# A change to a kernel

A Trainium2 kernel in raw Bass. Each change is traced through the code before it is run; then its result is given, and at the end why.

## The inputs

The reference program's inputs, by name, type and shape:

~~~text
x: float32 [4, 512, 256]
fside_16xSxS_0: float32 [16, 512, 512]
cond_64: float32 [4, 64]
mask_BxS_bk0: bool [4, 512]
mask_BxS_bf1: bool [4, 512]
L0_cond_g_in: float32 [256]
L0_cond_null_attn_bias: float32 [16]
L0_cond_Wq: float32 [256, 1024]
L0_cond_Wkv: float32 [256, 128]
L0_cond_Wo: float32 [1024, 256]
L0_cond_g_out: float32 [256]
L0_ffn_weight: float32 [256, 256]
L1_cond_g_norm: float32 [256]
L1_cond_Wq: float32 [256, 1024]
L1_cond_Wkv: float32 [256, 128]
L1_cond_q_scale: float32 [64]
L1_cond_k_scale: float32 [64]
L1_cond_null_attn_bias: float32 [16]
L1_cond_w0: float32 [1, 256]
L1_cond_b0: float32 [256]
L1_cond_g0: float32 [256]
L1_cond_w1: float32 [256, 256]
L1_cond_b1: float32 [256]
L1_cond_g1: float32 [256]
L1_cond_w2: float32 [256, 16]
L1_cond_b2: float32 [16]
L1_cond_Wout: float32 [1024, 256]
L1_cond_g_out: float32 [256]
L1_ffn_w_router: float32 [256, 8]
L1_ffn_w1: float32 [8, 256, 1024]
L1_ffn_w2: float32 [8, 1024, 256]
L1_ffn_bias: float32 [1, 1, 256]
L2_cond_wt: float32 [8, 256]
L2_cond_wg: float32 [8, 64]
L2_cond_w_gate: float32 [8, 256, 128]
L2_cond_w_up: float32 [8, 256, 128]
L2_cond_w_down: float32 [8, 128, 256]
L2_cond_sw_gate: float32 [256, 256]
L2_cond_sw_up: float32 [256, 256]
L2_cond_sw_down: float32 [256, 256]
L2_ffn_Wr: float32 [256, 8]
L2_ffn_W1: float32 [8, 256, 1024]
L2_ffn_W2: float32 [8, 1024, 256]
L3_cond_g_norm: float32 [256]
L3_cond_Wq: float32 [256, 1024]
L3_cond_Wkv: float32 [256, 128]
L3_cond_q_scale: float32 [64]
L3_cond_k_scale: float32 [64]
L3_cond_null_attn_bias: float32 [16]
L3_cond_w0: float32 [1, 256]
L3_cond_b0: float32 [256]
L3_cond_g0: float32 [256]
L3_cond_w1: float32 [256, 256]
L3_cond_b1: float32 [256]
L3_cond_g1: float32 [256]
L3_cond_w2: float32 [256, 16]
L3_cond_b2: float32 [16]
L3_cond_Wout: float32 [1024, 256]
L3_cond_g_out: float32 [256]
L3_ffn_gate_w: float32 [8, 256]
L3_ffn_w1: float32 [8, 256, 512]
L3_ffn_w2: float32 [8, 512, 256]
L3_ffn_w3: float32 [8, 256, 512]
~~~

## The kernel

This version passes the check below. Parts that the changes do not touch are left out, as marked.

~~~python
from contextlib import ExitStack, contextmanager
import concourse.bass as bass
from concourse import mybir
F32 = mybir.dt.float32
BF16 = mybir.dt.bfloat16
I32 = mybir.dt.int32
U8 = mybir.dt.uint8
ALU = mybir.AluOpType
ACT = mybir.ActivationFunctionType
AX = mybir.AxisListType
ds = bass.ds
P = 128
B, S, D = 4, 512, 256
T = B * S
NT = T // P
QT = S // P
KD = D // P
H, DH = 16, 64
# ... lines 19 to 23 left out
class Memory:
# ... lines 25 to 31 left out
        for semaphore in Memory.cleared:
# ... lines 33 to 36 left out
    def sb(self, name, shape, dt=F32):
        return self.stack.enter_context(self.nc.sbuf_tensor(f"{self.prefix}_{name}", shape, dt))
    def ps(self, name, shape, dt=F32):
        return self.stack.enter_context(self.nc.psum_tensor(f"{self.prefix}_{name}", shape, dt))
    def sem(self, name):
        self.semaphores.append(self.nc.alloc_semaphore(name=f"{self.prefix}_{name}"))
        return self.semaphores[-1]
    def start_at_one(self, *semaphores):
        for semaphore in semaphores:
# ... lines 46 to 49 left out
        semaphore, value = kept.get(name) or (self.nc.alloc_semaphore(name=name), 0)
# ... lines 51 to 62 left out
def inverse_root(pool, c, value, op, constant, summed, n, ready):
    pool.tensor_scalar(value, value, constant, None, op).then_inc(summed, 1)
    pool.wait_ge(summed, n)
    pool.tensor_tensor(value, value, c.minus_half[0:value.shape[0], 0:1].to_broadcast(list(value.shape)), ALU.pow).then_inc(ready, 1)
# ... lines 67 to 69 left out
def make_constants(nc, c, x):
    with ExitStack() as stack:
        m = Memory(nc, stack, "const")
        filled = m.sem("filled")
        done = m.sem("done")
# ... lines 75 to 79 left out
        def _(pool):
            pool.memset(c.ident[:], 0.0).then_inc(filled, 1)
            pool.memset(c.before[:], 1.0).then_inc(filled, 1)
            pool.memset(c.ones_b[:], 1.0).then_inc(done, 1)
# ... lines 84 to 91 left out
def relative_bias(nc, c, layers):
    with ExitStack() as stack:
        m = Memory(nc, stack, "rel")
        J = range(len(layers))
# ... lines 96 to 105 left out
        o_ps = [h_ps[j][0:H, 0:S // D, :].rearrange("p t d -> p (t d)") for j in J]
        loaded = [m.sem(f"loaded{j}") for j in J]
        rev_stored = [m.sem(f"rev_stored{j}") for j in J]
        names = "dist_made link mv_ready rooting rstd_ready pre_ready act_ready t_ready t_copied h_ready o_ready row_ready".split()
        (dist_made, link_s, mv_ready, rooting, rstd_ready, pre_ready, act_ready, t_ready, t_copied, h_ready, o_ready, row_ready) = (m.sem(x) for x in names)
        block = stack.enter_context(nc.Block())
        N = len(layers)
        @block.sync
        def _(sp):
# ... lines 115 to 120 left out
            for j, (_, rev) in enumerate(layers):
                sp.wait_ge(row_ready, N + j + 1)
# ... lines 123 to 126 left out
        def _(pool):
            pool.iota(dist_i[:], pattern=[[-P, QT]], base=S - 1, channel_multiplier=-1).then_inc(dist_made, 1)
            for n in range(2):
                for j in J:
                    pool.wait_ge(mv_ready, QT * (N * n + j + 1))
                    inverse_root(pool, c, mv[j][:, :, 1], ALU.add, EPS, rooting, N * n + j + 1, rstd_ready)
        @block.vector
        def _(dve):
# ... lines 135 to 146 left out
            def normalise(n, j, g):
                dve.wait_ge(rstd_ready, N * n + j + 1)
                for t in range(QT):
                    nc.vector.tensor_scalar(hid[j][:, t, :], hid[j][:, t, :], mv[j][:, t, 0:1], mv[j][:, t, 1:2],
                                            ALU.subtract, ALU.mult).then_inc(link_s, 1)
                linked[0] += QT
                dve.wait_ge(link_s, linked[0])
                nc.vector.tensor_tensor(hid[j][:], hid[j][:], g[:].unsqueeze(1).to_broadcast([P, QT, D]), ALU.mult).then_inc(pre_ready, 1)
            def copy_turned(n, j):
                dve.wait_ge(t_ready, N * n + j + 1)
# ... lines 157 to 160 left out
            for j in J:
                nc.vector.memset(out_row[j][:, S:REV], NEG).then_inc(row_ready, 1)
            for j in J:
                dve.wait_ge(loaded[j], 16 * 8)
                for t in range(QT):
                    nc.vector.scalar_tensor_tensor(out=hid[j][:, t, :], in0=w0[j][:], scalar=dist[:, t:t + 1], in1=b0[j][:],
                                                   op0=ALU.mult, op1=ALU.add).then_inc(link_s, 1)
# ... lines 168 to 183 left out
            for j in J:
                dve.wait_ge(o_ready, j + 1)
                nc.vector.tensor_scalar(out_row[j][:, 0:S], o_ps[j], b2[j][:, 0:1], None, ALU.add).then_inc(row_ready, 1)
        @block.scalar
        def _(a):
            for n in range(2):
                for j in J:
                    a.wait_ge(pre_ready, N * n + j + 1)
# ... lines 192 to 195 left out
        def _(pe):
            for n in range(2):
                for j in J:
                    pe.wait_ge(act_ready, N * n + j + 1)
# ... lines 200 to 205 left out
                for j in J:
                    pe.wait_ge(t_copied, KD * (N * n + j + 1))
# ... lines 208 to 219 left out
def attention_inputs(nc, c, l, w, cond, mask, stack, block):
# ... lines 221 to 238 left out
    q_ps = [m.ps(f"q_ps{n}", [P, 2, S]) for n in range(2)]
    qt_ps = m.ps("qt_ps", [P, HP, P])
    names = "loaded cleared link xn_ready xt_ready xt_copied kv_ready kv_read kdup_ready kt_ready kt_copied wn_ready".split()
    (loaded, cleared, link_s, xn_ready, xt_ready, xt_copied, kv_ready, kv_read, kdup_ready, kt_ready, kt_copied, wn_ready) = (m.sem(s) for s in names)
    names = "mv_ready rooting rstd_ready null_summed null_floored null_root k_summed k_floored k_root q_summed q_floored q_root".split()
    (mv_ready, rooting, rstd_ready, null_summed, null_floored, null_root, k_summed, k_floored, k_root, q_summed, q_floored, q_root) = (m.sem(s) for s in names)
    names = "q_ready q_copied q_squared q_kept qt_ready qt_copied_a qt_copied_v nsn_scaled nsn_ready".split()
    (q_ready, q_copied, q_squared, q_kept, qt_ready, qt_copied_a, qt_copied_v, nsn_scaled, nsn_ready) = (m.sem(s) for s in names)
# ... lines 247 to 249 left out
    def _(sp):
# ... lines 251 to 255 left out
        sp.dma_start(wkv[:, :, 0:2 * DH], w["Wkv"].rearrange("(k p) n -> p k n", p=P)).then_inc(loaded, 16)
        sp.dma_start(wq[:], w["Wq"].rearrange("(k p) n -> p k n", p=P)).then_inc(loaded, 16)
        for n in range(2):
            sp.dma_start(mask_w[DH * n:DH * n + 1, :], mask.rearrange("b s -> (b s)").rearrange("(a n) -> a n", a=1)).then_inc(loaded, 16)
        sp.dma_start(null_bias[:], row(w["null_attn_bias"])).then_inc(loaded, 16)
    def nulls_of(b, n):
        return c.nsn[:, b, n, :]
    @block.gpsimd
    def _(pool):
        pool.memset(c.kmask[:], 0.0).then_inc(cleared, 1)
        for b in range(B):
            pool.wait_ge(mv_ready, QT * (b + 1))
            inverse_root(pool, c, mv[:, b, :, 1], ALU.add, EPS, rooting, b + 1, rstd_ready)
# ... lines 269 to 272 left out
        for b in range(B):
            if cosine:
                for j in range(QT):
# ... lines 276 to 283 left out
                    pool.tensor_tensor(nulls_of(b, j), nulls_of(b, j), qn[:, t, :], ALU.mult).then_inc(nsn_scaled, 1)
                    pool.wait_ge(nsn_scaled, t + 1)
                    pool.tensor_tensor(nulls_of(b, j), nulls_of(b, j), null_bias[:], ALU.subtract).then_inc(nsn_ready, 1)
            else:
                pool.wait_ge(kv_read, 3 * (b + 1))
                for j in range(QT):
                    pool.tensor_tensor(nulls_of(b, j), nulls_of(b, j), null_bias[:], ALU.subtract).then_inc(nsn_ready, 1)
        pool.wait_ge(nsn_ready, NT)
    @block.vector
    def _(dve):
# ... lines 294 to 298 left out
        def null_and_mask():
            dve.wait_ge(loaded, 16 * n_loads)
            if cosine:
                nc.vector.tensor_tensor(nsq[:], null_k[:], null_k[:], ALU.mult).then_inc(link_s, 1)
                nc.vector.scalar_tensor_tensor(out=ks[:], in0=qs[:], scalar=8.0, in1=ks[:], op0=ALU.mult, op1=ALU.mult).then_inc(link_s, 1)
                linked[0] += 2
                dve.wait_ge(link_s, linked[0])
                nc.vector.tensor_reduce(nn[:], nsq[:], AX.X, ALU.add).then_inc(null_summed, 1)
            dve.wait_ge(cleared, 1)
            for n in range(2):
                at = slice(DH * n, DH * n + 1)
                link(nc.vector.tensor_scalar(c.kmask[at, :, :], mask_u[at, :].rearrange("a (b s) -> a b s", b=B), 1.0, -NEG,
                                             ALU.subtract, ALU.mult))
            if cosine:
                dve.wait_ge(null_root, 1)
                link(nc.vector.scalar_tensor_tensor(out=null_k[:], in0=null_k[:], scalar=nn[:, 0:1], in1=ks[:], op0=ALU.mult, op1=ALU.mult))
            flat = wq[:].rearrange("p k (h d) -> p (k h) d", d=DH)
            pair = null_k[:].unsqueeze(1).to_broadcast([P, H, DH])
            for k in range(KD):
                link(nc.vector.scalar_tensor_tensor(out=sq[k][:], in0=flat[:, H * k:H * (k + 1), :], scalar=-1.0 if cosine else -DH ** -0.5, in1=pair,
                                                    op0=ALU.mult, op1=ALU.mult))
                nc.vector.tensor_reduce(wkv[:, k, 2 * DH:], sq[k][:], AX.X, ALU.add).then_inc(wn_ready, 1)
# ... lines 321 to 329 left out
        def normalise(b):
            dve.wait_ge(rstd_ready, b + 1)
            for t in range(QT):
                nc.vector.tensor_scalar(xn[:, QT * b + t, :], c.x[:, QT * b + t, :], mv[:, b, t, 0:1], mv[:, b, t, 1:2],
                                        ALU.subtract, ALU.mult).then_inc(xn_ready, 1)
        def square_keys(b):
            dve.wait_ge(kv_read, 3 * (b + 1))
            link(nc.vector.tensor_tensor(ksq[:], kf[:, b, :, :], kf[:, b, :, :], ALU.mult))
            nc.vector.tensor_reduce(kn[:, b, :], ksq[:], AX.X, ALU.add).then_inc(k_summed, 1)
            dve.wait_ge(k_summed, b + 1)
        def keys(b):
            dve.wait_ge(kv_read, 3 * (b + 1))
            if cosine:
                dve.wait_ge(k_root, b + 1)
                link(nc.vector.tensor_tensor(kf[:, b, :, :], kf[:, b, :, :], kn[:, b, :].unsqueeze(2).to_broadcast([P, QT, DH]), ALU.mult))
            if b >= 2:
                dve.wait_ge(kt_ready, b - 1)
            for n in range(2):
                if cosine:
                    nc.vector.tensor_tensor(kdup[b % 2][:, :, n, :], kf[:, b, :, :], ks[:].unsqueeze(1).to_broadcast([P, QT, DH]), ALU.mult).then_inc(kdup_ready, 1)
                else:
                    nc.vector.tensor_scalar(kdup[b % 2][:, :, n, :], kf[:, b, :, :], DH ** -0.5, None, ALU.mult).then_inc(kdup_ready, 1)
        def sum_q(t):
            dve.wait_ge(q_squared, t + 1)
            nc.vector.tensor_reduce(qn[:, t, :], sq[t % 2][:], AX.X, ALU.add).then_inc(q_summed, 1)
        def keep_q(t):
            dve.wait_ge(q_copied, t + 1)
            dve.wait_ge(q_root, t + 1)
            nc.vector.tensor_tensor(q_sb[t % 4][:], q_sb[t % 4][:], qn[:, t, :].unsqueeze(2).to_broadcast([P, H, DH]), ALU.mult).then_inc(q_kept, 1)
        def take_qt(n):
            b, i = wide_q[n]
            dve.wait_ge(q_ready, n + 1)
            nc.vector.tensor_copy(c.qt[:, i, S * b:S * (b + 1)], q_ps[n // 2 % 2][:, n % 2, :]).then_inc(qt_copied_v, 1)
        statistics(0)
        statistics(1)
        normalise(0)
        statistics(2)
        statistics(3)
        normalise(1)
        null_and_mask()
        for b in range(B):
            if cosine:
                for j in range(QT):
# ... lines 373 to 378 left out
                    if j == 2:
                        keys(b)
                        if b + 2 < B:
                            normalise(b + 2)
            else:
                for i in range(HP):
                    if i == 4:
                        keys(b)
                        if b + 2 < B:
                            normalise(b + 2)
# ... lines 389 to 395 left out
    def _(a):
        def take_xt(b):
            a.wait_ge(xt_ready, b + 1)
            for k in range(KD):
                nc.scalar.activation(c.xt[:, k, S * b:S * (b + 1)], x_ps[:, k, :], ACT.Copy, scale=g[:, k:k + 1]).then_inc(xt_copied, 1)
        def take_kv(b):
            a.wait_ge(kv_ready, b + 1)
            kv = x_ps[:].rearrange("p k s -> p (k s)").rearrange("p (k s) -> p k s", k=KD)[:, :, 0:2 * NULLS].rearrange("p k (t n) -> p k t n", n=NULLS)
            nc.scalar.activation(kf[:, b, :, :].rearrange("p (k t) d -> p k t d", k=KD), kv[:, :, :, 0:DH], ACT.Copy).then_inc(kv_read, 1)
            nc.scalar.activation(c.v[:, QT * b:QT * (b + 1), :].rearrange("p (k t) d -> p k t d", k=KD), kv[:, :, :, DH:2 * DH], ACT.Copy).then_inc(kv_read, 1)
            nc.scalar.activation(c.nsn[:, b, :, :].rearrange("p (k t) d -> p k t d", k=KD), kv[:, :, :, 2 * DH:], ACT.Copy).then_inc(kv_read, 1)
        def take_kt(b):
            a.wait_ge(kt_ready, b + 1)
            nc.scalar.activation(c.kt[:, b, :], x_ps[:, 0, :], ACT.Copy).then_inc(kt_copied, 1)
        def take_q(t):
# ... lines 411 to 414 left out
            nc.scalar.activation(q_sb[t % 4][:].rearrange("p h d -> p (h d)"), flat, ACT.Copy).then_inc(q_copied, 1)
# ... lines 416 to 420 left out
        def turned_q(t):
            a.wait_ge(qt_ready, t + 1)
            nc.scalar.activation(c.qt[:, :, P * t:P * (t + 1)], qt_ps[:], ACT.Copy).then_inc(qt_copied_a, 1)
        def take_qt(n):
            b, i = wide_q[n]
            a.wait_ge(q_ready, n + 1)
            nc.scalar.activation(c.qt[:, i, S * b:S * (b + 1)], q_ps[n // 2 % 2][:, n % 2, :], ACT.Copy).then_inc(qt_copied_a, 1)
# ... lines 428 to 458 left out
    def _(pe):
        def turn_x(b):
# ... lines 461 to 463 left out
            for k in range(KD):
                for t in range(QT):
                    last = nc.tensor.transpose(x_ps[:, k, t * P:(t + 1) * P], xn[:, QT * b + t, k * P:(k + 1) * P], c.ident[:])
            last.then_inc(xt_ready, 1)
        def project_kv(b):
# ... lines 469 to 471 left out
            for t in range(QT):
                tok = slice(S * b + t * P, S * b + (t + 1) * P)
                for k in range(KD):
                    last = nc.tensor.matmul(x_ps[:, t // 2, NULLS * (t % 2):NULLS * (t % 2 + 1)], c.xt[:, k, tok], wkv[:, k, :], start=(k == 0), stop=(k == KD - 1))
            last.then_inc(kv_ready, 1)
        def turn_k(b):
# ... lines 478 to 481 left out
            for t in range(QT):
                last = nc.tensor.transpose(x_ps[:, 0, t * P:(t + 1) * P], kdup[b % 2][:, t, :, :].rearrange("p n d -> p (n d)"), c.ident[:])
            last.then_inc(kt_ready, 1)
        def project_q(t):
# ... lines 486 to 488 left out
            for n in range(2):
                for k in range(KD):
                    last = nc.tensor.matmul(q_ps[t % 2][:, n, :], c.xt[:, k, P * t:P * (t + 1)], wq[:, k, S * n:S * (n + 1)], start=(k == 0), stop=(k == KD - 1))
            last.then_inc(q_ready, 1)
        def turn_q(t):
            pe.wait_ge(q_kept, t + 1)
            if t:
                pe.wait_ge(qt_copied_a, t)
            for i in range(HP):
                last = nc.tensor.transpose(qt_ps[:, i, :], q_sb[t % 4][:, 2 * i:2 * i + 2, :].rearrange("p h d -> p (h d)"), c.ident[:])
            last.then_inc(qt_ready, 1)
        def project_qt(n):
            b, i = wide_q[n]
            if n >= 4:
                pe.wait_ge(qt_copied_v if n % 2 else qt_copied_a, n // 2 - 1)
            for k in range(KD):
                last = nc.tensor.matmul(q_ps[n // 2 % 2][:, n % 2, :], wq[:, k, P * i:P * (i + 1)], c.xt[:, k, S * b:S * (b + 1)], start=(k == 0), stop=(k == KD - 1))
            last.then_inc(q_ready, 1)
        pe.wait_ge(loaded, 16 * n_loads)
        turn_x(0)
        for b in range(B):
            pe.wait_ge(xt_copied, KD * (b + 1))
            if cosine:
                for j in range(QT):
                    t = QT * b + j
                    project_q(t)
                    if j == 0:
                        project_kv(b)
                    if j == 2 and b + 1 < B:
                        turn_x(b + 1)
                    if j == 3:
                        turn_k(b)
                    if t >= 2:
                        turn_q(t - 2)
            else:
                for i in range(HP):
                    project_qt(HP * b + i)
                    if i == 1:
                        project_kv(b)
                    if i == 4 and b + 1 < B:
                        turn_x(b + 1)
                    if i == 7:
                        turn_k(b)
        if cosine:
            for t in (NT - 2, NT - 1):
                turn_q(t)
def rounds(engine, n, one):
    one(0, True, False)
    with engine.Fori(1, n - 1) as i:
        one(i, False, False)
    one(n - 1, False, True)
def counted(engine, value):
    return value if isinstance(value, int) else engine.to_reg(value)
def attention(nc, c, l, bias_of, causal_select):
    cosine = l != 0
    ORDER = (0, 3, 1, 2)
# ... lines 545 to 583 stand in the diff
        def _(sp):
            if cosine:
                sp.wait_ge(c.bands_stored, 32)
            for i in range(HP):
                if i >= 2:
                    sp.wait_ge(s_read, 2 * ROUND * (i - 1))
                if cosine:
                    for hh in range(2):
                        sp.dma_start(bias[i % 2][hh][:], bias_of(i, hh)).then_inc(bias_loaded[i % 2][0], 16)
                else:
                    for q in ORDER:
                        for hh in range(2):
                            sp.dma_start(bias[i % 2][hh][q][:], bias_of(i, hh, q)).then_inc(bias_loaded[i % 2][q], 16)
        @block.gpsimd
        def _(pool):
            def select(i, q):
                if causal_select:
                    pool.wait_ge(bias_loaded[i % 2][q], 32 * (i // 2 + 1))
                    for hh in range(2):
# ... lines 603 to 625 stand in the diff
                i, q, b = steps[p]
                n = P * (q + 1)
                if p % B == 0:
                    if causal_select:
                        dve.wait_ge(bias_ready, 2 * (p // B + 1))
                    elif p % ROUND == 0:
                        dve.wait_ge(bias_loaded[i % 2][0], 32 * (i // 2 + 1))
# ... lines 633 to 667 stand in the diff
                i, q, b = steps[p]
                n = P * (q + 1)
# ... lines 670 to 701 stand in the diff
                i, q, b = steps[p]
                n = P * (q + 1)
# ... lines 704 to 737 stand in the diff
                    for hh in range(2):
                        last = nc.tensor.matmul(o_ps[DH * hh:DH * (hh + 1), b, :], c.v[:, QT * b + kb, :],
                                                pt[p % 4][:, P * ((q + 1) * hh + kb):P * ((q + 1) * hh + kb + 1)], start=(kb == 0), stop=(kb == q))
                last.then_inc(pv_done, 1)
            scores(0)
            scores(1)
# ... lines 744 to 755 stand in the diff
    g = m.sb("g", [P, D])
    null_v = m.sb("null_v", [P, 1])
    null_cols = m.sb("null_cols", [P, HP, H])
    null_w = m.sb("null_w", [H, D])
    pn_t = m.sb("pn_t", [H, 2, S])
    yn = m.sb("yn", [P, 2, QT, D])
    stats, mv = m.sb("stats", [P, QT, 6]), m.sb("mv", [P, QT, 2])
    y_ps = [m.ps(f"y_ps{n}", [P, QT, D]) for n in range(2)]
    two_banks = m.ps("two_banks", [P, KD, S])
    pn_ps, nw_ps = two_banks[:, 0, :], two_banks[:, 1, 0:D]
    loaded, cleared, cols_ready, nw_ready, nw_copied = (m.sem(x) for x in ("loaded", "cleared", "cols_ready", "nw_ready", "nw_copied"))
    pn_ready, pn_copied, y_ready, yn_ready, h_ready, link_s = (m.sem(x) for x in ("pn_ready", "pn_copied", "y_ready", "yn_ready", "h_ready", "link"))
    mv_ready, rooting, rstd_ready = m.sem("mv_ready"), m.sem("rooting"), m.sem("rstd_ready")
    @block.sync
    def _(sp):
        sp.dma_start(wo[:], w_out.rearrange("(c p) n -> p c n", p=P)).then_inc(loaded, 16)
        sp.dma_start(g[:], row(g_out)).then_inc(loaded, 16)
        for n in range(2):
            sp.dma_start(null_v[DH * n:DH * (n + 1), :], cond[1:2, :].rearrange("a d -> d a")).then_inc(loaded, 16)
        for dst, src, semaphore in later:
            sp.dma_start(dst, src).then_inc(semaphore, 16)
    @block.gpsimd
    def _(pool):
        pool.memset(null_cols[:], 0.0).then_inc(cleared, 1)
        pool.wait_ge(loaded, 64)
        for b in range(B):
            pool.wait_ge(mv_ready, QT * (b + 1))
            inverse_root(pool, c, mv[:, :, 1], ALU.add, EPS, rooting, b + 1, rstd_ready)
            pool.wait_ge(yn_ready, QT * (b + 1))
            pool.tensor_tensor(c.h[:, QT * b:QT * (b + 1), :], yn[:, b % 2, :, :], g[:].unsqueeze(1).to_broadcast([P, QT, D]),
                               ALU.mult).then_inc(h_ready, 1)
        pool.wait_ge(h_ready, B)
    @block.scalar
    def _(a):
        a.wait_ge(nw_ready, 1)
        nc.scalar.activation(null_w[:], nw_ps[0:H, :], ACT.Copy).then_inc(nw_copied, 1)
        for b in range(B):
            a.wait_ge(pn_ready, b + 1)
            if b >= 2:
                a.wait_ge(y_ready, b - 1)
            nc.scalar.activation(pn_t[:, b % 2, :], pn_ps[0:H, :], ACT.Copy).then_inc(pn_copied, 1)
    @block.vector
    def _(dve):
        linked = [0]
        def link(ins):
            linked[0] += 1
            ins.then_inc(link_s, 1)
            dve.wait_ge(link_s, linked[0])
        dve.wait_ge(loaded, 64)
        dve.wait_ge(cleared, 1)
        flat = null_cols[:].rearrange("p c h -> p (c h)")
        for n in range(2):
            rows = slice(DH * n, DH * (n + 1))
            nc.vector.tensor_copy(flat[rows, n:n + (H + 2) * (HP - 1) + 1:H + 2], null_v[rows, :].to_broadcast([DH, HP])).then_inc(cols_ready, 1)
        for b in range(B):
# ... lines 811 to 820 left out
            for t in range(QT):
                nc.vector.tensor_scalar(yn[:, b % 2, t, :], y_ps[b % 2][:, t, :], mv[:, t, 0:1], mv[:, t, 1:2],
                                        ALU.subtract, ALU.mult).then_inc(yn_ready, 1)
    @block.tensor
    def _(pe):
# ... lines 826 to 830 left out
        for b in range(B):
            if b >= 1:
                pe.wait_ge(pn_copied, b)
            for q in range(QT):
                last = nc.tensor.transpose(pn_ps[0:H, P * q:P * (q + 1)], c.p_null[:, b, q, :], c.ident[:])
# ... lines 836 to 841 left out
            for q in range(QT):
                for p in range(HP):
                    nc.tensor.matmul(y_ps[b % 2][:, q, :], c.out_t[:, p, S * b + P * q:S * b + P * (q + 1)], wo[:, p, :],
# ... lines 845 to 848 left out
class TernaryLinear:
    def __init__(self, nc, c, weight, stack):
# ... lines 851 to 853 left out
        self.part, self.scale = m.sb("part", [P, 1]), m.sb("scale", [P, 1])
        self.h_t = m.sb("h_t", [P, 2, KD, S])
        self.s_ps = m.ps("s_ps", [P, 1])
        names = "loaded part_ready sum_ready w_ready wt_ready wt_copied ht_ready ht_copied y_ready x_ready link".split()
        (self.loaded, self.part_ready, self.sum_ready, self.w_ready, self.wt_ready, self.wt_copied, self.ht_ready, self.ht_copied,
         self.y_ready, self.x_ready, self.link_s) = (m.sem(x) for x in names)
    def prepare(self, block):
        nc, c, w, part, scale = self.nc, self.c, self.w, self.part, self.scale
# ... lines 862 to 866 left out
        def _(dve):
# ... lines 868 to 873 left out
            nc.vector.tensor_reduce(part[:], w[:], AX.XY, ALU.add, apply_absolute_value=True).then_inc(self.part_ready, 1)
            dve.wait_ge(self.sum_ready, 1)
            link(nc.vector.tensor_scalar(scale[:], self.s_ps[:], 1.0 / (D * D), EPS, ALU.mult, ALU.max))
            link(nc.vector.reciprocal(part[:], scale[:]))
            link(nc.vector.tensor_scalar(w[:], w[:], part[:, 0:1], ROUND, ALU.mult, ALU.add))
            link(nc.vector.tensor_scalar(w[:], w[:], ROUND, -1.0, ALU.subtract, ALU.max))
            nc.vector.tensor_scalar(w[:], w[:], 1.0, None, ALU.min).then_inc(self.w_ready, 1)
        @block.tensor
        def _(pe):
            pe.wait_ge(self.part_ready, 1)
            nc.tensor.matmul(self.s_ps[:], c.ones_f[:], part[:], start=True, stop=True).then_inc(self.sum_ready, 1)
    def apply(self, block, h_ready, h_ps, y_ps, y_read):
        nc, c, w, w_t, h_t = self.nc, self.c, self.w, self.w_t, self.h_t
        @block.vector
        def _(dve):
            for b in range(B):
                dve.wait_ge(self.y_ready, b + 1)
                nc.vector.scalar_tensor_tensor(out=c.x[:, QT * b:QT * (b + 1), :], in0=y_ps[b % 2][:], scalar=self.scale[:, 0:1],
                                               in1=c.x[:, QT * b:QT * (b + 1), :], op0=ALU.mult, op1=ALU.add).then_inc(self.x_ready, 1)
            dve.wait_ge(self.x_ready, B)
        @block.scalar
        def _(a):
            a.wait_ge(self.wt_ready, 1)
            for k in range(KD):
                nc.scalar.activation(w_t[:, k, :], h_ps[:, k, 0:D], ACT.Copy).then_inc(self.wt_copied, 1)
            for b in range(B):
# ... lines 900 to 902 left out
                for k in range(KD):
                    nc.scalar.activation(h_t[:, b % 2, k, :], h_ps[:, k, :], ACT.Copy).then_inc(self.ht_copied, 1)
        @block.tensor
        def _(pe):
            pe.wait_ge(self.w_ready, 1)
            for k in range(KD):
                for o in range(KD):
                    last = nc.tensor.transpose(h_ps[:, k, P * o:P * (o + 1)], w[:, o, P * k:P * (k + 1)], c.ident[:])
            last.then_inc(self.wt_ready, 1)
            pe.wait_ge(self.wt_copied, KD)
            for b in range(B):
# ... lines 914 to 916 left out
                for k in range(KD):
                    for t in range(QT):
                        last = nc.tensor.transpose(h_ps[:, k, P * t:P * (t + 1)], c.h[:, QT * b + t, P * k:P * (k + 1)], c.ident[:])
# ... lines 920 to 932 left out
def shared(nc, stack):
    c = Shared()
    m = Memory(nc, stack, "all")
    c.ident, c.ones_f, c.minus_half = m.sb("ident", [P, P]), m.sb("ones_f", [P, P]), m.sb("minus_half", [P, 1])
    c.before, c.ones_b = m.sb("before", [P, P], BF16), m.sb("ones_b", [P, P], BF16)
# ... lines 938 to 940 left out
    c.x_loaded, c.bands_stored, c.rows_cleared = m.sem("x_loaded"), m.sem("bands_stored"), m.sem("rows_cleared")
    return c
def attention_memory(nc, stack, c, l):
    m = Memory(nc, stack, f"mem{l}")
    c.kt = m.sb("kt", [P, B, S])
    c.v = m.sb("v", [P, NT, DH])
    c.kmask = m.sb("kmask", [P, B, S], BF16)
    c.nsn, c.p_null = m.sb("nsn", [P, B, QT, H]), m.sb("p_null", [P, B, QT, H])
    c.qt = m.sb("qt", [P, HP, T])
    c.out_t = c.qt
def band_bias(band):
    def bias_of(i, hh):
        return band[i * 2 + hh, :, :]
# ... lines 954 to 960 left out
def route(nc, c, mx, src, w_router, sorted_rows, r, ahead, stack, block, after=None, beside=None, cond=None, w_cond=None):
# ... lines 962 to 964 left out
    g_t, wg_t = m.sb("g_t", [DH, B]), m.sb("wg_t", [DH, E])
# ... lines 966 to 979 left out
    x_ps = [m.ps(f"x_ps{n}", [P, S]) for n in range(2)]
    l_ps, r_ps = m.ps("l_ps", [P, NT, E]), m.ps("r_ps", [P, NT + 1, E])
    w_ps = r_ps[:, 0:KD, :]
    names = "loaded iota_ready iota_f wt_ready wr_ready xt_ready xt_copied logits_ready lg_ready exp_ready sel_ready rank_ready pos_ready link".split()
    (loaded, iota_ready, iota_f, wt_ready, wr_ready, xt_ready, xt_copied, logits_ready, lg_ready, exp_ready, sel_ready, rank_ready,
     pos_ready, link_s) = (m.sem(x) for x in names)
# ... lines 986 to 996 left out
        for dst, weight, semaphore in ahead:
# ... lines 998 to 1016 left out
    def _(a):
        if mx.by_rows:
            a.wait_ge(wt_ready, 1)
            nc.scalar.activation(wr[:], w_ps, ACT.Copy).then_inc(wr_ready, 1)
        for b in range(B):
            for k in range(KD):
                a.wait_ge(xt_ready, KD * b + k + 1)
                nc.scalar.activation(c.xt[:, k, S * b:S * (b + 1)], x_ps[k][:], ACT.Copy).then_inc(xt_copied, 1)
        a.wait_ge(lg_ready, 1)
        nc.scalar.activation(ex[:], ex[:], ACT.Exp, scale=mx.temperature).then_inc(exp_ready, 1)
# ... lines 1027 to 1029 left out
    def _(pe):
        if mx.by_rows:
            pe.wait_ge(loaded, 16 * n_loads)
            for k in range(KD):
                last = nc.tensor.transpose(w_ps[:, k, :], wr_rows[:, P * k:P * (k + 1)], c.ident[0:E, 0:E])
            last.then_inc(wt_ready, 1)
        for b in range(B + 1):
            if b < B:
                if after is not None:
                    pe.wait_ge(after[0], after[1] * QT * (b + 1))
                for k in range(KD):
                    if b >= 1:
                        pe.wait_ge(xt_copied, KD * (b - 1) + k + 1)
                    for t in range(QT):
                        last = nc.tensor.transpose(x_ps[k][:, P * t:P * (t + 1)], src[:, QT * b + t, P * k:P * (k + 1)], c.ident[:])
                    last.then_inc(xt_ready, 1)
            if b >= 1:
# ... lines 1047 to 1051 left out
                for t in range(QT * (b - 1), QT * b):
# ... lines 1053 to 1055 left out
                    if cond is not None:
                        last = nc.tensor.matmul(l_ps[:, t, :], g_t[:, b - 1:b].to_broadcast([DH, P]), wg_t[:], start=False, stop=True)
# ... lines 1058 to 1066 left out
    def _(dve):
# ... lines 1068 to 1091 left out
        if mx.top == 2:
            V.tensor_tensor(sel[:, 0:NT, :], hot[0][:], hot[1][:], ALU.add).then_inc(sel_ready, 1)
# ... lines 1094 to 1140 left out
class CapacityWeights:
    def __init__(self, nc, stack, mx, w1, w2):
# ... lines 1143 to 1145 left out
        self.w1_loaded, self.w2_loaded = ([m.sem(f"{x}_loaded{n}") for n in range(2)] for x in ("w1", "w2"))
# ... lines 1147 to 1150 left out
def experts_by_capacity(nc, c, mx, cw, sorted_rows, expert_rows, r, func, bias=None):
# ... lines 1152 to 1154 left out
    with ExitStack() as stack:
# ... lines 1156 to 1163 left out
        xs_loaded = [m.sem(f"xs_loaded{n}") for n in range(2)]
        bias_sb = m.sb("bias", [P, D]) if bias is not None else None
        names = "xt_ready xt_copied h_ready hid_ready y_ready y_copied bias_loaded prepared".split()
        (xt_ready, xt_copied, h_ready, hid_ready, y_ready, y_copied, bias_loaded, prepared) = (m.sem(x) for x in names)
# ... lines 1168 to 1175 left out
        def _(sp):
# ... lines 1177 to 1180 left out
            if bias is not None:
                sp.dma_start(bias_sb[:], row(bias.rearrange("a b d -> (a b d)"))).then_inc(bias_loaded, 16)
# ... lines 1183 to 1192 left out
        def _(pool):
            for rows in r.rows:
                pool.memset(rows[:], 0.0).then_inc(prepared, 1)
            if bias is not None:
                pool.wait_ge(bias_loaded, 16)
                pool.tensor_tensor(c.x[:], c.x[:], bias_sb[:].unsqueeze(1).to_broadcast([P, NT, D]), ALU.add).then_inc(prepared, 1)
            if r.rows:
                pool.wait_ge(prepared, len(r.rows) + (bias is not None))
# ... lines 1201 to 1209 left out
        def _(pe):
            def turn(i, n):
                pe.wait_ge(xs_loaded[n], i * 16 + 16)
                for k in range(KD):
                    pe.wait_ge(xt_copied, i * (2 * KD) + KD * n + 1)
                    for t in range(CT):
                        last = nc.tensor.transpose(x_ps[k][:, P * t:P * (t + 1)], xs[n][:, t, P * k:P * (k + 1)], c.ident[:])
                    last.then_inc(xt_ready, 1)
# ... lines 1218 to 1280 left out
class TileWeights:
    def __init__(self, nc, stack, mx, weights):
# ... lines 1283 to 1287 left out
        self.loaded = m.sem("loaded")
        self.loads = [(t[:], w.rearrange("e (k p) f -> p (e k) f", p=P), self.loaded)
                      for t, w in zip((self.wa, self.wb, self.wd), weights)]
def experts_by_tile(nc, c, mx, tw, sorted_rows, expert_rows, r):
    F = mx.hidden
    FC = F // P
    G = 4
    wa, wb, wd = tw.wa, tw.wb, tw.wd
    with ExitStack() as stack:
# ... lines 1297 to 1309 left out
        xs_loaded = [m.sem(f"xs_loaded{n}") for n in range(G)]
# ... lines 1311 to 1313 left out
        (xt_ready, xt_copied, ab_ready, act_ready, lin_ready, hid_ready, ht_ready, ht_copied, y_ready, y_copied) = (m.sem(x) for x in names)
# ... lines 1315 to 1318 left out
        def _(sp):
# ... lines 1320 to 1323 left out
            with sp.Fori(0, R - 1) as i:
                for n in range(G):
                    turned = sp.to_reg(i * G + n + 1)
                    sp.wait_ge(xt_ready, 1)
                    sp.wait_ge(xt_ready, turned)
# ... lines 1329 to 1382 left out
        def _(a):
            def one(i, first, last):
                for n in range(G + (2 if last else 0)):
                    if n < G:
# ... lines 1387 to 1391 left out
                        nc.scalar.activation(act[n % 2][:], a_ps[n % 2][:, 0:F], ACT.Copy if mx.gate else ACT.Silu).then_inc(act_ready, 1)
                    if n < G + 1 and not (first and n < 1):
# ... lines 1394 to 1397 left out
                        nc.scalar.activation(hid_t[v % 2][:], t_ps[:], ACT.Copy).then_inc(ht_copied, 1)
                    if not (first and n < 2):
# ... lines 1400 to 1403 left out
                        nc.scalar.activation(ys[v % G][:], y_ps[v % 2][:], ACT.Copy).then_inc(y_copied, 1)
            rounds(a, R, one)
        @block.vector
        def _(dve):
# ... lines 1408 to 1412 left out
            def one(i, first, last):
                for n in range(G):
                    if n + 1 < G or not last:
                        take_x(i, n + 1, first)
                    if n < G:
# ... lines 1418 to 1426 left out
                        nc.vector.tensor_tensor(hid[n % 2][:], (lin if mx.gate else act)[n % 2][:], b_ps[n % 2][:, 0:F], ALU.mult).then_inc(hid_ready, 1)
            take_x(0, 0, True)
            rounds(dve, R, one)
def combine(nc, c, mx, expert_rows, r, start, dst, stack, block, rows=None):
# ... lines 1431 to 1433 left out
    cleared, added = m.sem("cleared"), m.sem("added")
    G = 4
# ... lines 1436 to 1446 left out
    def _(dve):
        if clear:
            nc.vector.memset(rows[0][:, NT // 2:, :], 0.0).then_inc(cleared, 1)
        for t in range(NT):
            if t % G == 0:
                dve.wait_ge(got[t // G][0], got[t // G][1] + 16 * G * mx.top)
            for k in range(mx.top):
                nc.vector.scalar_tensor_tensor(out=dst[:, t, :], in0=rows[k][:, t, :], scalar=r.weight[k][:, t:t + 1],
                                               in1=(start if k == 0 else dst)[:, t, :], op0=ALU.mult,
                                               op1=ALU.add).then_inc(added, 1)
                dve.wait_ge(added, mx.top * t + k + 1)
    return added, mx.top
class SharedExpert:
    def __init__(self, nc, c, w_gate, w_up, w_down, stack):
# ... lines 1461 to 1469 left out
        (self.loaded, self.gu_ready, self.act_ready, self.lin_ready, self.hid_ready, self.ht_ready, self.ht_copied, self.y_ready,
         self.h_ready) = (m.sem(x) for x in names)
# ... lines 1472 to 1501 left out
    def scalar(self, a):
        nc = self.nc
        for t in range(NT + 2):
            if t < NT:
# ... lines 1506 to 1508 left out
                nc.scalar.activation(self.act[t % 2][:], self.gu_ps[t % 2][:, 0, :], ACT.Copy).then_inc(self.act_ready, 1)
            if 1 <= t <= NT:
# ... lines 1511 to 1513 left out
                nc.scalar.activation(self.hid_t[(t - 1) % 2][:], self.t_ps[:], ACT.Copy).then_inc(self.ht_copied, 1)
    def vector(self, dve):
        nc = self.nc
        for t in range(NT + 2):
            if t < NT:
# ... lines 1519 to 1527 left out
                nc.vector.tensor_tensor(self.hid[n][:], self.lin[n][:], self.gu_ps[n][:, 1, :], ALU.mult).then_inc(self.hid_ready, 1)
# ... lines 1529 to 1538 left out
def clear_rows(nc, c, rows):
    with ExitStack() as stack:
        m = Memory(nc, stack, "clr")
        zeroed = m.sem("zeroed")
# ... lines 1543 to 1557 left out
def build(nc, d, out):
# ... lines 1559 to 1569 left out
    with ExitStack() as stack:
# ... lines 1571 to 1631 left out
        with ExitStack() as inner:
# ... lines 1633 to 1637 left out
            with stage(nc) as (stack, block):
                added, per_tile = combine(nc, c, f3, done, r, c.x, c.x, stack, block)
                out_stored = Memory(nc, stack, "end").sem("out_stored")
# ... lines 1641 to 1663 left out
~~~

## The check

Each version is built for the chip and then run in the instruction-level simulator with its race detector on. The run must end, and the outputs must be finite and agree with the reference within bounds. A version can fail by a data race, a semaphore race, a deadlock, NaN or inf, wrong values, a read of memory that it has not written, or a refusal by the build. The simulator fills memory that was never written with NaN and refuses most reads of bytes that still belong to an earlier tile.

## Change 1, to the kernel above

~~~diff
--- before.py
+++ after.py
@@ -545,39 +545,35 @@
     NG = HP * QT
     NP = NG * B
     ROUND = QT * B
-    LAG = 3
+    N = S + 1
     with ExitStack() as stack:
         m = Memory(nc, stack, f"att{l}")
         if cosine:
             bias = [[m.sb(f"bias{n}{hh}", [P, S]) for hh in range(2)] for n in range(2)]
         else:
             bias = [[[m.sb(f"bias{n}{hh}{q}", [P, P * (q + 1)]) for q in range(QT)] for hh in range(2)] for n in range(2)]
-        sc = [c.h[:, QT * n:QT * (n + 1), :].rearrange("p t d -> p (t d)").rearrange("p (h s) -> p h s", h=2) for n in range(4)]
-        pr = [m.sb(f"pr{n}", [P, 2, S]) for n in range(3)]
+        sc = [c.h[:].rearrange("p t d -> p (t d)")[:, 2 * N * n:2 * N * (n + 1)].rearrange("p (h s) -> p h s", h=2) for n in range(3)]
+        pr = [m.sb(f"pr{n}", [P, 2, N]) for n in range(4)]
         pt = [m.sb(f"pt{n}", [P, 2 * S]) for n in range(4)]
         nmax, rsum, rinv = (m.sb(x, [P, B, QT, H]) for x in ("nmax", "rsum", "rinv"))
-        rexp = m.sb("rexp", [P, B, 2, DH])
-        rb_sb = m.sb("rb_sb", [P, B, P])
-        s_ps = [[m.ps(f"s_ps{n}{hh}", [P, S]) for hh in range(2)] for n in range(2)]
-        pt_ps = m.ps("pt_ps", [P, 2, 2 * QT, DH])
+        s_ps = [m.ps(f"s_ps{n}", [P, S]) for n in range(3)]
+        pt_ps = [m.ps(f"pt_ps{n}", [P, 2, 2 * QT, DH]) for n in range(2)]
         o_ps = m.ps("o_ps", [P, B, P])
-        rb_ps = m.ps("rb_ps", [P, B, P])
         bias_loaded = [[m.sem(f"bias_loaded{n}{q}") for q in range(1 if cosine else QT)] for n in range(2)]
-        names = ("bias_ready s_ready s_read p_ready pt_ready pt_copied pv_done null_less null_ready sum_ready rinv_ready rexp_ready "
-                 "rb_ready rb_copied out_ready null_out").split()
-        (bias_ready, s_ready, s_read, p_ready, pt_ready, pt_copied, pv_done, null_less, null_ready, sum_ready, rinv_ready, rexp_ready,
-         rb_ready, rb_copied, out_ready, null_out) = (m.sem(x) for x in names)
+        names = "bias_ready s_ready s_read null_in p_ready rinv_ready p_norm null_out pt_ready pv_done out_ready".split()
+        (bias_ready, s_ready, s_read, null_in, p_ready, rinv_ready, p_norm, null_out, pt_ready, pv_done, out_ready) = (m.sem(x) for x in names)
         block = stack.enter_context(nc.Block())
+        pt_copied = [m.sem(f"pt_copied{n}") for n in range(2)]
         steps = [(i, q, b) for i in range(HP) for q in ORDER for b in range(B)]
         def bias_ap(i, q, hh):
             return bias[i % 2][hh][:, P * (QT - 1 - q):S] if cosine else bias[i % 2][hh][q][:]
         def turned(p):
             blocks = 2 * (steps[p][1] + 1)
             return (pt[p % 4][:, 0:P * blocks].rearrange("p (c n s) -> p c n s", n=2, s=DH),
-                    pt_ps[:, :, 0:blocks, :].rearrange("p n c s -> p c n s"))
-        def group_ap(tile, G):
-            i, q, _ = steps[B * G]
-            return tile[:, :, q, 2 * i:2 * i + 2]
+                    pt_ps[p % 2][:, :, 0:blocks, :].rearrange("p n c s -> p c n s"))
+        def pair_ap(tile, p):
+            i, q, b = steps[p]
+            return tile[:, b, q, 2 * i:2 * i + 2]
         def taken_by_vector(p):
             return steps[p][1] == 0 or p % 2 == 1
         @block.sync
@@ -603,23 +599,31 @@
                         diag = bias[i % 2][hh][q][:, P * q:P * (q + 1)]
                         pool.affine_select(out=diag, in_=diag, compare_op=ALU.is_ge, fill=NEG, base=0,
                                            pattern=[[-1, P]], channel_multiplier=1).then_inc(bias_ready, 1)
+            def null_scores(p):
+                n = P * (steps[p][1] + 1)
+                if p >= 3:
+                    pool.wait_ge(p_ready, 2 * (p - 2))
+                pool.tensor_copy(sc[p % 3][:, :, n], pair_ap(c.nsn, p)).then_inc(null_in, 1)
+            def normalise(p):
+                i, q, b = steps[p]
+                n = P * (q + 1)
+                pool.wait_ge(rinv_ready, p + 1)
+                for hh in range(2):
+                    h = 2 * i + hh
+                    pool.tensor_scalar(pr[p % 4][:, hh, 0:n], pr[p % 4][:, hh, 0:n], rinv[:, b, q, h:h + 1], None, ALU.mult).then_inc(p_norm, 1)
+                pool.tensor_tensor(pair_ap(c.p_null, p), pr[p % 4][:, :, n], pair_ap(rinv, p), ALU.mult).then_inc(null_out, 1)
             for q in ORDER[0:2]:
                 select(0, q)
-            for G in range(NG):
-                if G + 2 < NG:
-                    i, q, _ = steps[B * (G + 2)]
+            null_scores(0)
+            for p in range(NP + 1):
+                if p % B == 0 and p // B + 2 < NG:
+                    i, q, _ = steps[p + 2 * B]
                     select(i, q)
-                pool.wait_ge(s_read, 2 * B * (G + 1))
-                pool.tensor_tensor(group_ap(c.p_null, G), group_ap(nmax, G), group_ap(c.nsn, G), ALU.subtract).then_inc(null_less, 1)
-                pool.wait_ge(null_ready, G + 1)
-                pool.wait_ge(p_ready, 2 * B * (G + 1))
-                pool.tensor_tensor(group_ap(rsum, G), group_ap(rsum, G), group_ap(c.p_null, G), ALU.add).then_inc(sum_ready, 1)
-                pool.wait_ge(rinv_ready, G + 1)
-                if G:
-                    pool.wait_ge(rb_ready, G)
-                pool.tensor_copy(rexp[:], group_ap(rinv, G).unsqueeze(3).to_broadcast([P, B, 2, DH])).then_inc(rexp_ready, 1)
-                pool.tensor_tensor(group_ap(c.p_null, G), group_ap(c.p_null, G), group_ap(rinv, G), ALU.mult).then_inc(null_out, 1)
-            pool.wait_ge(null_out, NG)
+                if p + 1 < NP:
+                    null_scores(p + 1)
+                if p >= 1:
+                    normalise(p - 1)
+            pool.wait_ge(null_out, NP)
         @block.vector
         def _(dve):
             def largest(p):
@@ -633,35 +637,26 @@
                 for hh in range(2):
                     h = 2 * i + hh
                     dve.wait_ge(s_ready, 2 * p + hh + 1)
-                    if p >= 4:
-                        dve.wait_ge(p_ready, 2 * (p - 4) + hh + 1)
-                    nc.vector.tensor_tensor_reduce(sc[p % 4][:, hh, 0:n], s_ps[p % 2][hh][:, 0:n], bias_ap(i, q, hh), -1.0, c.nsn[:, b, q, h:h + 1],
+                    if p >= 3:
+                        dve.wait_ge(p_ready, 2 * (p - 3) + hh + 1)
+                    nc.vector.tensor_tensor_reduce(sc[p % 3][:, hh, 0:n], s_ps[(2 * p + hh) % 3][:, 0:n], bias_ap(i, q, hh), -1.0, c.nsn[:, b, q, h:h + 1],
                                                    ALU.add, ALU.min, nmax[:, b, q, h:h + 1]).then_inc(s_read, 1)
+            def invert(p):
+                dve.wait_ge(p_ready, 2 * (p + 1))
+                nc.vector.reciprocal(pair_ap(rinv, p), pair_ap(rsum, p)).then_inc(rinv_ready, 1)
             def take_pt(p):
                 dve.wait_ge(pt_ready, 2 * (p + 1))
                 if p >= 4:
                     dve.wait_ge(pv_done, p - 3)
-                nc.vector.tensor_copy(*turned(p)).then_inc(pt_copied, 1)
-            def invert(G):
-                dve.wait_ge(sum_ready, G + 1)
-                nc.vector.reciprocal(group_ap(rinv, G), group_ap(rsum, G)).then_inc(rinv_ready, 1)
-            def put_out(G):
-                i, q, _ = steps[B * G]
-                dve.wait_ge(rb_copied, G + 1)
-                dve.wait_ge(pv_done, B * (G + 1))
-                nc.vector.tensor_tensor(c.out_t[:, i, :].rearrange("p (b q s) -> p b q s", b=B, q=QT)[:, :, q, :],
-                                        o_ps[:], rb_sb[:], ALU.mult).then_inc(out_ready, 1)
+                nc.vector.tensor_copy(*turned(p)).then_inc(pt_copied[p % 2], 1)
             largest(0)
-            for p in range(NP + 4):
+            for p in range(NP + 3):
+                if 1 <= p <= NP:
+                    invert(p - 1)
                 if p + 1 < NP:
                     largest(p + 1)
-                if 1 <= p <= NP and taken_by_vector(p - 1):
-                    take_pt(p - 1)
-                if p % B == 0 and p:
-                    invert(p // B - 1)
-                if p % B == 2 and p > B:
-                    put_out(p // B - 1)
-            dve.wait_ge(out_ready, NG)
+                if p >= 3 and taken_by_vector(p - 3):
+                    take_pt(p - 3)
         @block.scalar
         def _(a):
             def exponentials(p):
@@ -670,32 +665,30 @@
                 for hh in range(2):
                     h = 2 * i + hh
                     a.wait_ge(s_read, 2 * p + hh + 1)
-                    if p >= 3 and hh == 0:
-                        a.wait_ge(pt_ready, 2 * (p - 2))
-                    nc.scalar.activation(pr[p % 3][:, hh, 0:n], sc[p % 4][:, hh, 0:n], ACT.Exp, scale=-1.0, bias=nmax[:, b, q, h:h + 1],
+                    if hh == 0:
+                        a.wait_ge(null_in, p + 1)
+                        if p >= 4:
+                            a.wait_ge(pt_ready, 2 * (p - 3))
+                            a.wait_ge(null_out, p - 3)
+                    nc.scalar.activation(pr[p % 4][:, hh, 0:n + 1], sc[p % 3][:, hh, 0:n + 1], ACT.Exp, scale=-1.0, bias=nmax[:, b, q, h:h + 1],
                                          accum_out=rsum[:, b, q, h:h + 1]).then_inc(p_ready, 1)
-            def null_keys(G):
-                a.wait_ge(null_less, G + 1)
-                nc.scalar.activation(group_ap(c.p_null, G), group_ap(c.p_null, G), ACT.Exp).then_inc(null_ready, 1)
             def take_pt(p):
                 a.wait_ge(pt_ready, 2 * (p + 1))
                 if p >= 4:
                     a.wait_ge(pv_done, p - 3)
-                nc.scalar.activation(*turned(p), ACT.Copy).then_inc(pt_copied, 1)
-            def take_rb(G):
-                a.wait_ge(rb_ready, G + 1)
-                if G:
-                    a.wait_ge(out_ready, G)
-                nc.scalar.activation(rb_sb[:], rb_ps[:], ACT.Copy).then_inc(rb_copied, 1)
+                nc.scalar.activation(*turned(p), ACT.Copy).then_inc(pt_copied[p % 2], 1)
+            def put_out(G):
+                i, q, _ = steps[B * G]
+                a.wait_ge(pv_done, B * (G + 1))
+                nc.scalar.activation(c.out_t[:, i, :].rearrange("p (b q s) -> p b q s", b=B, q=QT)[:, :, q, :], o_ps[:], ACT.Copy).then_inc(out_ready, 1)
             for p in range(NP + 4):
                 if p < NP:
                     exponentials(p)
-                if p < NP and p % B == B - 1:
-                    null_keys(p // B)
-                if 1 <= p <= NP and not taken_by_vector(p - 1):
-                    take_pt(p - 1)
-                if p % B == 2 and p > B:
-                    take_rb(p // B - 1)
+                if 3 <= p < NP + 3 and not taken_by_vector(p - 3):
+                    take_pt(p - 3)
+                if p % B == 3 and p > B:
+                    put_out(p // B - 1)
+            a.wait_ge(out_ready, NG)
         @block.tensor
         def _(pe):
             def scores(p):
@@ -704,34 +697,29 @@
                 tok = slice(S * b + P * q, S * b + P * (q + 1))
                 for hh in range(2):
                     d = slice(DH * hh, DH * (hh + 1))
-                    if p >= 2:
-                        pe.wait_ge(s_read, 2 * (p - 2) + hh + 1)
-                    nc.tensor.matmul(s_ps[p % 2][hh][:, 0:n], c.ones_b[d, :], c.kmask[d, b, 0:n], start=True, stop=False)
+                    k = 2 * p + hh
+                    if k >= 3:
+                        pe.wait_ge(s_read, k - 2)
+                    nc.tensor.matmul(s_ps[k % 3][:, 0:n], c.ones_b[d, :], c.kmask[d, b, 0:n], start=True, stop=False)
                 for hh in range(2):
                     d = slice(DH * hh, DH * (hh + 1))
-                    nc.tensor.matmul(s_ps[p % 2][hh][:, 0:n], c.qt[d, i, tok], c.kt[d, b, 0:n], start=False, stop=True).then_inc(s_ready, 1)
+                    k = 2 * p + hh
+                    nc.tensor.matmul(s_ps[k % 3][:, 0:n], c.qt[d, i, tok], c.kt[d, b, 0:n], start=False, stop=True).then_inc(s_ready, 1)
             def turn(p):
                 q = steps[p][1]
-                if p:
-                    pe.wait_ge(pt_copied, p)
+                if p >= 2:
+                    pe.wait_ge(pt_copied[p % 2], p // 2)
                 for hh in range(2):
-                    pe.wait_ge(p_ready, 2 * p + hh + 1)
+                    pe.wait_ge(p_norm, 2 * p + hh + 1)
                     for kb in range(q + 1):
                         for n in range(2):
                             d = slice(DH * n, DH * (n + 1))
-                            last = nc.tensor.transpose(pt_ps[:, n, (q + 1) * hh + kb, :], pr[p % 3][d, hh, P * kb:P * (kb + 1)], c.ident[d, d])
+                            last = nc.tensor.transpose(pt_ps[p % 2][:, n, (q + 1) * hh + kb, :], pr[p % 4][d, hh, P * kb:P * (kb + 1)], c.ident[d, d])
                             if hh == 1 and kb == q:
                                 last.then_inc(pt_ready, 1)
-            def turn_sums(G):
-                pe.wait_ge(rexp_ready, G + 1)
-                if G:
-                    pe.wait_ge(rb_copied, G)
-                for b in range(B):
-                    last = nc.tensor.transpose(rb_ps[:, b, :], rexp[:, b, :, :].rearrange("p n d -> p (n d)"), c.ident[:])
-                last.then_inc(rb_ready, 1)
             def values(p):
                 _, q, b = steps[p]
-                pe.wait_ge(pt_copied, p + 1)
+                pe.wait_ge(pt_copied[p % 2], p // 2 + 1)
                 if b == 0 and p:
                     pe.wait_ge(out_ready, p // B)
                 for kb in range(q + 1):
@@ -744,12 +732,10 @@
             for p in range(NP + 4):
                 if p + 2 < NP:
                     scores(p + 2)
-                if p < NP:
-                    turn(p)
-                if p % B == 1 and p > B:
-                    turn_sums(p // B - 1)
-                if LAG <= p < NP + LAG:
-                    values(p - LAG)
+                if 2 <= p < NP + 2:
+                    turn(p - 2)
+                if p >= 4:
+                    values(p - 4)
 def attention_output(nc, c, l, w_out, g_out, cond, later, stack, block):
     m = Memory(nc, stack, f"out{l}")
     wo = m.sb("wo", [P, HP, D])
~~~

### Trace

1. Hunks in order.
 - Setup: `LAG` goes and `N = S + 1` comes. `sc` becomes three [P, 2, 513] views of `c.h`, and `pr` four [P, 2, 513] tiles. `rexp`, `rb_sb`, `rb_ps` go. `s_ps` is three single-bank tiles, `pt_ps` two tiles, `pt_copied` two semaphores made after the Block. `pair_ap` replaces `group_ap`.
 - Pool: `null_scores` puts the null score in column n of `sc`; `normalise` scales `pr` by `rinv` and writes `c.p_null`.
 - DVE: `sc` and `s_ps` rings of 3, `invert` per step, `take_pt` at distance 3, `put_out` gone.
 - ACT: exp over n+1 columns, `null_keys` and `take_rb` gone, `put_out` arrives.
 - PE: bank ring k % 3, `turn` at distance 2, `values` at distance 4, `turn_sums` gone.

2. Space and bounds. PSUM: `s_ps` 3 banks, each `pt_ps` 2*8*64 fp32 = 2 banks, so 4, and `o_ps` 1: eight in all, against 4 + 2 + 1 + 1 before. `c.h` holds 16*256 = 4096 fp32 per partition, and three slots use 3*2*513 = 3078. SBUF: `pr` grows from 12288 to 16416 bytes while `rexp` and `rb_sb` return 4096, a net 32 bytes. The total cannot be formed from the printed lines, and the growth is tiny. For q = 3, n = 512 is the last index of a 513 row.

3. Is the mathematics unchanged? `largest` writes -(s+bias) and takes the minimum with `c.nsn`, so `nmax` is minus the maximum. Exp gives exp(-sc + nmax). Column n holds nsn, giving exp(nmax - nsn), which is what the removed `null_less` and `null_keys` made. `accum_out` now covers the null column, replacing the removed add. `normalise` scales only 0:n, then `c.p_null` = `pr[:, :, n]` * `rinv`: scaled once. `put_out` is a plain copy, since `pr` is already scaled. The values agree.

4. `sc` ring. Is column n safe when step p-3 had a larger n? `null_scores(p)` waits `p_ready >= 2*(p-2)`, both exponentials of p-3, and those waited for `s_read` of p-3. `largest(p)` waits `p_ready >= 2*(p-3)+hh+1`; exp(p-3) had waited `null_in >= p-2`, so the old null column is written and read before it is overwritten. Within step p the two writers touch 0:n and n, which are disjoint. Exp waits `s_read` and `null_in >= p+1`, so every column 0:n+1 is written.

5. `pr` ring. Exp(p) rewrites `pr[p % 4]` after `pt_ready >= 2*(p-3)`, all transposes of p-4, and `null_out >= p-3`, the null read of p-4. For p = 4 these are 2 and 1. `normalise(p)` waits `rinv_ready >= p+1`; `invert(p)` waited for both exponentials. `turn(p)` waits `p_norm >= 2p+hh+1`. Pool's in-place scaling keeps each partition on its own core. The null product reads column n, which the preceding Pool instructions do not write.

6. `s_ps` ring. For k = 2p+hh, `scores` waits `s_read >= k-2`, which is the read of k-3. k = 3: value 1, `largest(0)` hh 0. A bank now alternates between row tiles 0-63 and 64-127. The Trainium skill's PSUM page says writes of different row tiles into one bank must not overlap. The bank's earlier matmul has completed before DVE could raise that `s_read`, and the two rows of one `scores` call use different banks (k and k+1). No overlap follows.

7. `pt_copied`. Odd steps are all DVE; even steps go to DVE when q = 0 and otherwise to ACT. Can another engine's increment fill the even count early? `turn(p)` waits p//2, and copy p needs `turn(p)`, so only copies 0, 2, .., p-2 can have counted: the exact set. `values(p)` waits p//2+1; for p = 3 that is 2, copies 1 and 3. Copy p+2 cannot precede copy p because `turn(p+2)` waits on it. The semaphores are made after the Block is entered; the builder only names and allocates there, and `attention_inputs` allocates likewise with a block in hand.

8. `pt` and `o_ps`. Copy p waits `pv_done >= p-3`, that is `values(p-4)`. `values(4g)` waits `out_ready >= g`, and `put_out` waits `pv_done >= 4(G+1)`. DVE and ACT may read different `pt_ps` tiles together, in different banks. The two row tiles of a transpose write different n, 512 fp32 apart, so different banks. `c.out_t` is `c.qt`: `put_out(G)` writes tokens of (i, q), whose `scores` precede `values` in PE's order, and the Trainium skill's TensorE page has matmuls complete in order, so `pv_done` covers them.

9. Deadlock, one middle trip, p = 4g+4. PE: `scores(4g+6)` needs `largest(4g+5)` hh 0, at DVE trip 4g+4, which needs exp(4g+3) for its `invert` and exp(4g+2). `turn(4g+2)` needs Pool trip 4g+3, which needs `invert(4g+2)` and exp(4g+1). `values(4g)` needs `put_out(g-1)` at ACT trip 4g+3, which needs `values(4g-1)` at PE trip 4g+3. That PE trip needs `largest(4g+4)`, `turn(4g+1)` and copy 4g-1, from DVE trip 4g+2. Exp(4g+3) needs `turn(4g-1)` and `null_out(4g-1)`, all earlier. Every edge goes back in trip, or within one trip in an acyclic order.

10. Ends, with NP = 128. DVE to p = 130: `take_pt(127)`. ACT to 131: 131 % 4 = 3, `put_out(31)`; the first is p = 7, G = 0, so 32 = NG. PE to 131: `values(127)`. Pool to 128: `normalise(127)`. First trips: `scores(1)` needs `s_read` 1, which `largest(0)` gives from `scores(0)`.

11. Removed Pool waits on `s_read`. Bias reload is guarded by SP's own `s_read >= 2*ROUND*(i-1)`, and `select` by `bias_loaded`. `select` runs two groups ahead: group g at Pool trip 4g-8, and `largest(4g)` at DVE trip 4g-1, so `bias_ready` arrives. Operands: Pool touches only SBUF; the copy is [P, 2] to [P, 2]; the `rinv` scalar is [P, 1].

12. Weighing. No fault was met. The riskiest new access is the null column in the `sc` ring, closed by `pool.wait_ge(p_ready, 2 * (p - 2))` and `a.wait_ge(null_in, p + 1)`. What remains is the unformed SBUF total with 32 added bytes and builder checks not printed. The forecast is that the version should pass.

Verdict before the run: it passes the check (chance of passing: 88 in 100).

### Result

The version passed the check. It also gave the right result on a Trainium2 chip.

## Why change 1 passed

A near version failed with a semaphore race:

~~~text
SemaphoreRace: DVE (I-1971) increments semaphore 176:att0_pt_copied from 5 to 6 and is not ordered after PE (I-4415)'s wait for it >= 5, which can be met by Activation (I-3226) (incremented it to 5) and also by this update: on hardware the wait may pass after either.
~~~

From that version to this one:

~~~diff
--- before.py
+++ after.py
@@ -561,7 +561,8 @@
         o_ps = m.ps("o_ps", [P, B, P])
         bias_loaded = [[m.sem(f"bias_loaded{n}{q}") for q in range(1 if cosine else QT)] for n in range(2)]
-        names = "bias_ready s_ready s_read null_in p_ready rinv_ready p_norm null_out pt_ready pt_copied pv_done out_ready".split()
-        (bias_ready, s_ready, s_read, null_in, p_ready, rinv_ready, p_norm, null_out, pt_ready, pt_copied, pv_done, out_ready) = (m.sem(x) for x in names)
+        names = "bias_ready s_ready s_read null_in p_ready rinv_ready p_norm null_out pt_ready pv_done out_ready".split()
+        (bias_ready, s_ready, s_read, null_in, p_ready, rinv_ready, p_norm, null_out, pt_ready, pv_done, out_ready) = (m.sem(x) for x in names)
         block = stack.enter_context(nc.Block())
+        pt_copied = [m.sem(f"pt_copied{n}") for n in range(2)]
         steps = [(i, q, b) for i in range(HP) for q in ORDER for b in range(B)]
         def bias_ap(i, q, hh):
@@ -648,5 +649,5 @@
                 if p >= 4:
                     dve.wait_ge(pv_done, p - 3)
-                nc.vector.tensor_copy(*turned(p)).then_inc(pt_copied, 1)
+                nc.vector.tensor_copy(*turned(p)).then_inc(pt_copied[p % 2], 1)
             largest(0)
             for p in range(NP + 3):
@@ -676,5 +677,5 @@
                 if p >= 4:
                     a.wait_ge(pv_done, p - 3)
-                nc.scalar.activation(*turned(p), ACT.Copy).then_inc(pt_copied, 1)
+                nc.scalar.activation(*turned(p), ACT.Copy).then_inc(pt_copied[p % 2], 1)
             def put_out(G):
                 i, q, _ = steps[B * G]
@@ -708,5 +709,5 @@
                 q = steps[p][1]
                 if p >= 2:
-                    pe.wait_ge(pt_copied, p - 1)
+                    pe.wait_ge(pt_copied[p % 2], p // 2)
                 for hh in range(2):
                     pe.wait_ge(p_norm, 2 * p + hh + 1)
@@ -719,5 +720,5 @@
             def values(p):
                 _, q, b = steps[p]
-                pe.wait_ge(pt_copied, p + 1)
+                pe.wait_ge(pt_copied[p % 2], p // 2 + 1)
                 if b == 0 and p:
                     pe.wait_ge(out_ready, p // B)
~~~

The easiest place to break was the count of `pt` copies. Copies come from two engines: `taken_by_vector` sends every step with q = 0 (steps 0 to 3 are the first) and every odd step to DVE, other even steps to Activation. Step 4 has q = 3, so copy 4 is Activation's and copy 5 DVE's.

In the near version both raised one `pt_copied`. `pe.wait_ge(pt_copied, p - 1)` in `turn(6)` asks for 5, meant as copies 0 to 4. `turn(5)` has already been issued, so copy 5 can finish first and supply the fifth count while Activation still reads the tile that `turn(6)` overwrites. The message matches: Activation raised it to 5, DVE from 5 to 6. The waiting instruction is likely that of `turn(6)`; `values(4)` also waits for 5, and the message does not say which. Harm on a chip: not run.

Here `pe.wait_ge(pt_copied[p % 2], p // 2)` makes `turn(6)` ask for 3 on the even semaphore. Only copies 0, 2 and 4 can have raised it, since copy 6 needs `turn(6)`. `values(4)` asks for the same 3, already reached.

The deciding rule comes from the message: a wait must not be reachable through an alternative, unordered increment. The ring and parity come from the code.

The trace in hindsight. The forecast was right. Step 7 decided it: it asked whether another engine could "fill the even count early" and closed it with the exact set of copies 0 to p-2, which is the near version's fault.

Recounted: eight banks, net 32 bytes, `turn(6)` at 3, `put_out(31)` at trip 131, and the waits of the middle trip all hold. 

Step 7's remark that the builder "only names and allocates" for semaphores made after the Block leaned partly on left-out lines; the pass settles it. The pass also settles the open SBUF total and builder checks of step 12.

To carry over. When a single-buffered PSUM tile copied out by two engines becomes double-buffered, check whether the other engine's next copy can supply the count a wait expects. One semaphore per buffer closes this when each copy needs the preceding copy of its own buffer.
